# A change to a kernel

A Trainium2 kernel in Tile. Each change is traced through the code before it is run; then its result is given, and at the end why.

## The kernel

This version passes the check below.

~~~python
from contextlib import ExitStack
import numpy as np
import concourse.bass as bass
import concourse.tile as tile
from concourse import mybir
from concourse.bass import ds, ts
from concourse.masks import make_identity
from concourse._compat import with_exitstack
F32 = mybir.dt.float32
BF16 = mybir.dt.bfloat16
I32 = mybir.dt.int32
U32 = mybir.dt.uint32
AF = mybir.ActivationFunctionType
ALU = mybir.AluOpType
AX = mybir.AxisListType
SP = mybir.EngineType.SP
PSUM = bass.MemoryType.PSUM
P = 128
PATCH, STRIDE = 16, 8
NF = PATCH // 2 + 1
EPS = 1e-5
TERMS = list(range(NF)) + [NF + f for f in range(1, NF - 1)]
NT = len(TERMS)
J = STRIDE // 2
BQ, BK, BV, DEC, G1, B1, G2, B2, MB1 = 0, 2, 4, 6, 8, 10, 12, 14, 16
TT = 4
BLK = TT * P
GR = 256
NEXP = 8
ROW = 260
C_COEF = 0
C_TID = C_COEF + J * NT
C_IOTA = C_TID + TT
C_BASE = C_IOTA + NEXP
C_PADT = C_BASE + NEXP
C_N = C_PADT + 2
def sizes(tokens):
    cap = -(-tokens // GR) * GR + GR
    slots = 2 * tokens // GR + NEXP - 1
    return cap, slots
@with_exitstack
def vit_tower_kernel(
    ctx: ExitStack,
    tc: tile.TileContext,
    x: bass.AP,
    cst: bass.AP,
    wtok: bass.AP,
    wqkv: bass.AP,
    vecs: bass.AP,
    w1: bass.AP,
    w2: bass.AP,
    mb2: bass.AP,
    rw: bass.AP,
    ew: bass.AP,
    out: bass.AP,
    PER: int,
    VB: int,
):
    nc = tc.nc
    D = wtok.shape[1]
    C = wtok.shape[0] // (2 * NF)
    H = w1.shape[1]
    E = NEXP
    KD, KH = D // P, H // P
    XC = x.shape[1]
    NBLK = x.shape[0] // P
    TOK = NBLK * BLK
    N2 = BLK // VB // 2
    CAP, SLOTS = sizes(TOK)
    EW = ew.shape[1]
    LASTB = E * CAP // GR
    const = ctx.enter_context(tc.tile_pool(name="const", bufs=1))
    xpool = ctx.enter_context(tc.tile_pool(name="xp", bufs=3))
    dram = ctx.enter_context(tc.tile_pool(name="dram", bufs=1, space=bass.MemoryType.DRAM))
    xreg = dram.tile([E * CAP + GR, ROW], F32, name="xreg")
    def load_x(k):
        xt = xpool.tile([P, XC], F32, name="xt")
        nc.sync.dma_start(out=xt, in_=x[ts(k, P), :])
        return xt
    cs_sb = const.tile([P, cst.shape[1]], F32)
    nc.scalar.dma_start(out=cs_sb, in_=cst)
    wA = const.tile([P, J, D], F32)
    wB = const.tile([P, J, D], F32)
    wM = const.tile([P, J, D], F32)
    with tc.tile_pool(name="prep", bufs=1) as prep:
        wf = prep.tile([P, NT, D], F32)
        wv = wtok.rearrange("(r c) d -> c r d", c=C)
        for h in range(2):
            rows = slice(h * C, (h + 1) * C)
            nc.scalar.dma_start(out=wf[rows, 0:NF, :], in_=wv[:, 0:NF, :])
            nc.scalar.dma_start(out=wf[rows, NF:NT, :], in_=wv[:, NF + 1 : 2 * NF - 1, :])
        odd = prep.tile([P, J, D], F32)
        for j in range(J):
            for par, dst in ((0, wM), (1, odd)):
                for r in range(par, NT, 2):
                    c = C_COEF + j * NT + r
                    if r == par:
                        nc.vector.tensor_scalar(dst[:, j, :], wf[:, r, :], cs_sb[:, c : c + 1], None, ALU.mult)
                    else:
                        nc.vector.scalar_tensor_tensor(
                            dst[:, j, :], wf[:, r, :], cs_sb[:, c : c + 1], dst[:, j, :], ALU.mult, ALU.add
                        )
            nc.vector.scalar_tensor_tensor(wA[:, j, :], wM[:, j, :], 0.5, odd[:, j, :], ALU.mult, ALU.add)
            nc.vector.scalar_tensor_tensor(wB[:, j, :], wM[:, j, :], -0.5, odd[:, j, :], ALU.mult, ALU.add)
    vec = const.tile([P, vecs.shape[1]], F32)
    nc.scalar.dma_start(out=vec, in_=vecs)
    wqkv_sb = const.tile([P, 3, KD, D], F32)
    nc.scalar.dma_start(out=wqkv_sb, in_=wqkv.rearrange("w (k p) d -> p w k d", p=P))
    w1_sb = const.tile([P, KD, H], F32)
    nc.scalar.dma_start(out=w1_sb, in_=w1.rearrange("(k p) h -> p k h", p=P))
    w2_sb = const.tile([P, KH, D], F32)
    nc.scalar.dma_start(out=w2_sb, in_=w2.rearrange("(k p) d -> p k d", p=P))
    rw_sb = const.tile([P, KD, 32], F32)
    nc.gpsimd.memset(rw_sb, 0.0)
    nc.scalar.dma_start(out=rw_sb[:, :, 0:E], in_=rw.rearrange("(k p) e -> p k e", p=P))
    mb2_sb = const.tile([P, D], F32)
    nc.scalar.dma_start(out=mb2_sb, in_=mb2.partition_broadcast(P))
    ident = const.tile([P, P], F32)
    make_identity(nc, ident)
    before = const.tile([P, P], BF16)
    nc.gpsimd.memset(before, 1.0)
    nc.gpsimd.affine_select(
        before, before, pattern=[[1, P]], compare_op=ALU.is_gt, fill=0.0, base=0, channel_multiplier=-1
    )
    every = const.tile([P, P], BF16)
    nc.gpsimd.memset(every, 1.0)
    iota_e = cs_sb[:, C_IOTA : C_IOTA + E]
    starts = cs_sb[:, C_BASE + 1 : C_BASE + E]
    nidx = cs_sb[:, C_N : C_N + SLOTS]
    pad = const.tile([P, 2, ROW], F32)
    nc.gpsimd.memset(pad, 0.0)
    nc.gpsimd.tensor_copy(pad[:, :, D], cs_sb[:, C_PADT : C_PADT + 2])
    nc.gpsimd.memset(pad[:, :, D + 1 : D + 2], -1.0)
    pad_dma = nc.sync.dma_start(out=xreg[E * CAP : E * CAP + GR, :].rearrange("(p i) c -> p i c", i=2), in_=pad)
    tc.add_to_no_dep_group("scatter", pad_dma.ins)
    nc.sync.dma_start(out=out[TOK : TOK + GR, :].rearrange("(p i) d -> p i d", i=2), in_=pad[:, :, 0:D])
    tab = const.tile([P, SLOTS], F32)
    nc.vector.memset(tab, 0.0)
    cur = const.tile([P, E], F32, name="cur0")
    nc.vector.tensor_scalar(cur, cs_sb[:, C_BASE : C_BASE + E], float(GR), None, ALU.mult)
    filled = cs_sb[:, C_BASE : C_BASE + E]
    total = const.tile([P, 1], F32, name="total0")
    nc.vector.memset(total, 0.0)
    ones_e = const.tile([P, E], F32)
    nc.vector.memset(ones_e, 1.0)
    one = ctx.enter_context(tc.tile_pool(name="one", bufs=1))
    two = ctx.enter_context(tc.tile_pool(name="two", bufs=2))
    three = ctx.enter_context(tc.tile_pool(name="three", bufs=3))
    small = ctx.enter_context(tc.tile_pool(name="small", bufs=2))
    p_mm = ctx.enter_context(tc.tile_pool(name="p_mm", bufs=4, space=PSUM))
    p_tm = ctx.enter_context(tc.tile_pool(name="p_tm", bufs=3, space=PSUM))
    p_sm = ctx.enter_context(tc.tile_pool(name="p_sm", bufs=1, space=PSUM))
    def rsqrt(v, name):
        n = v.shape[1]
        half = small.tile([P, n], I32, name=f"{name}_i")
        nc.vector.tensor_scalar(half, v.bitcast(I32), 1, None, ALU.logical_shift_right)
        yi = small.tile([P, n], I32, name=f"{name}_y")
        nc.vector.tensor_scalar(yi, half, -1.0, float(0x5F3759DF), ALU.mult, ALU.add)
        y = yi.bitcast(F32)
        a = small.tile([P, n], F32, name=f"{name}_a")
        for _ in range(3):
            nc.vector.tensor_tensor(a, y, y, ALU.mult)
            nc.vector.scalar_tensor_tensor(a, a, -0.5, v, ALU.mult, ALU.mult)
            nc.vector.scalar_tensor_tensor(y, a, 1.5, y, ALU.add, ALU.mult)
        return y
    def stats(src):
        st = small.tile([P, TT, 6], F32, name="st")
        mv = small.tile([P, TT, 2], F32, name="mv")
        for t in range(TT):
            nc.vector.bn_stats(st[:, t, :], src[:, t, :])
            nc.vector.bn_aggr(mv[:, t, :], st[:, t, :])
        ve = small.tile([P, TT], F32, name="ve")
        nc.vector.tensor_scalar(ve, mv[:, :, 1], EPS, None, ALU.add)
        return mv, rsqrt(ve, "rs")
    def normalize(dst, src, mv, r):
        for t in range(TT):
            nc.vector.tensor_scalar(
                dst[:, t, 0:D], src[:, t, :], mv[:, t, 0:1], r[:, t : t + 1], ALU.subtract, ALU.mult
            )
    def to_features(src, natural, g=None, b=None):
        dst = three.tile([P, KD, BLK], F32, name="hT")
        for k in range(KD):
            ps = p_mm.tile([P, BLK], F32, name="mm")
            for t in range(TT):
                nc.tensor.transpose(ps[:, ts(t, P)], src[:, t, ts(k, P)], ident)
            o, i = dst[:, k, :], ps
            if not natural:
                o = o.rearrange("f (g p a) -> f g a p", g=2, a=2)
                i = ps.rearrange("f (g a p) -> f g a p", g=2, a=2)
            if g is None:
                nc.scalar.copy(o, i)
            else:
                nc.scalar.activation(
                    o, i, AF.Identity, bias=vec[:, b + k : b + k + 1], scale=vec[:, g + k : g + k + 1]
                )
        return dst
    def feature_mm(w, rhs, m):
        ps = p_mm.tile([P, BLK], F32, name="mm")
        for k in range(KD):
            nc.tensor.matmul(ps, lhsT=w[:, k, ts(m, P)], rhs=rhs[:, k, :], start=k == 0, stop=k == KD - 1)
        return ps
    class Block:
        def __init__(self, k):
            self.k = k
        def pairs(self):
            xt = load_x(self.k)
            ev = xt[:, 0 : J * VB * (N2 + 1)].rearrange("q (a n) -> q a n", n=N2 + 1)
            self.odd = xt[:, J * VB * (N2 + 1) :].rearrange("q (j a) -> q j a", j=J)
            od = self.odd.rearrange("q j (v n) -> q (j v) n", n=N2)
            self.dif = two.tile([P, 2, J, VB * N2], F32, name="dif")
            d = self.dif.rearrange("q w j (v n) -> q w (j v) n", n=N2)
            nc.gpsimd.tensor_tensor(d[:, 0], ev[:, :, 0:N2], od, ALU.subtract)
            nc.gpsimd.tensor_tensor(d[:, 1], od, ev[:, :, 1:], ALU.subtract)
        def tokens(self):
            def product(ps, d, g, wt):
                for j in range(J):
                    nc.tensor.matmul(ps, lhsT=d[:, j, ts(g, P)], rhs=wt[:, j, :], start=j == 0, stop=j == J - 1)
            self.h = h = three.tile([P, TT, D], F32, name="h")
            ps = p_tm.tile([P, 2, D], F32, name="tm")
            for g in range(2):
                product(ps[:, g, :], self.odd, g, wM)
            both = two.tile([P, 2, D], F32, name="both")
            nc.scalar.copy(both, ps)
            for g in range(2):
                ps = p_tm.tile([P, 2, D], F32, name="tm")
                product(ps[:, 0, :], self.dif[:, 0], g, wA)
                product(ps[:, 1, :], self.dif[:, 1], g, wB)
                nc.vector.tensor_tensor(
                    h[:, 2 * g : 2 * g + 2, :], ps, both[:, g : g + 1, :].to_broadcast([P, 2, D]), ALU.add
                )
        def norm1(self):
            mv, r1 = stats(self.h)
            v2 = small.tile([P, TT], F32, name="v2")
            nc.vector.tensor_tensor(v2, r1, r1, ALU.mult)
            nc.vector.tensor_tensor(v2, v2, mv[:, :, 1], ALU.mult)
            nc.vector.tensor_scalar(v2, v2, EPS, None, ALU.add)
            r2 = rsqrt(v2, "rt")
            nc.vector.tensor_tensor(r2, r2, r1, ALU.mult)
            self.r1 = small.tile([P, TT], F32, name="r1")
            nc.vector.tensor_copy(self.r1, r1)
            self.shift = small.tile([P, TT], F32, name="shift")
            nc.vector.scalar_tensor_tensor(self.shift, mv[:, :, 0], -1.0, r1, ALU.mult, ALU.mult)
            self.z = two.tile([P, TT, D], F32, name="z")
            normalize(self.z, self.h, mv, r2)
        def features1(self):
            self.hT = to_features(self.z, False, G1, B1)
        def qkv(self, carry):
            hT = self.hT
            ks = one.tile([P, KD, BLK], F32, name="ks")
            self.ret = mem = two.tile([P, KD, BLK], F32, name="mem")
            for m in range(KD):
                at = slice(m, m + 1)
                pk = feature_mm(wqkv_sb[:, 1], hT, m)
                nc.scalar.activation(ks[:, m, :], pk, AF.Identity, bias=vec[:, BK + m : BK + m + 1])
                pv = feature_mm(wqkv_sb[:, 2], hT, m)
                nc.vector.scalar_tensor_tensor(
                    ks[:, m, :], pv, vec[:, BV + m : BV + m + 1], ks[:, m, :], ALU.add, ALU.mult
                )
                nc.vector.tensor_tensor_scan(
                    mem[:, m, :],
                    vec[:, DEC + m : DEC + m + 1].to_broadcast([P, BLK]),
                    ks[:, m, :],
                    0.0 if self.k % PER == 0 else carry[:, at],
                    ALU.mult,
                    ALU.add,
                )
                nc.vector.tensor_copy(carry[:, at], mem[:, m, BLK - 1 : BLK])
                pq = feature_mm(wqkv_sb[:, 0], hT, m)
                nc.vector.scalar_tensor_tensor(
                    mem[:, m, :], pq, vec[:, BQ + m : BQ + m + 1], mem[:, m, :], ALU.add, ALU.mult
                )
        def norm2(self):
            h, x1 = self.h, two.tile([P, TT, D], F32, name="z")
            for g in range(2):
                ps = p_tm.tile([P, 2, D], F32, name="tm")
                for a in range(2):
                    for k in range(KD):
                        cols = self.ret[:, k, g * 2 * P + a : (g + 1) * 2 * P : 2]
                        nc.tensor.transpose(ps[:, a, ts(k, P)], cols, ident)
                for a in range(2):
                    t = 2 * g + a
                    nc.vector.scalar_tensor_tensor(
                        x1[:, t, :], h[:, t, :], self.r1[:, t : t + 1], ps[:, a, :], ALU.mult, ALU.add
                    )
            mv, r = stats(x1)
            for t in range(TT):
                nc.vector.scalar_tensor_tensor(
                    h[:, t, :], x1[:, t, :], self.shift[:, t : t + 1], h[:, t, :], ALU.add, ALU.add
                )
            normalize(x1, x1, mv, r)
            nc.gpsimd.tensor_tensor(h, h, mb2_sb.unsqueeze(1).to_broadcast([P, TT, D]), ALU.add)
            self.z = x1
        def features2(self):
            self.hT = to_features(self.z, True, G2, B2)
        def mlp1(self):
            self.aT = aT = one.tile([P, KH, BLK], F32, name="aT")
            for m in range(KH):
                ps = feature_mm(w1_sb, self.hT, m)
                nc.scalar.activation(aT[:, m, :], ps, AF.Relu, bias=vec[:, MB1 + m : MB1 + m + 1])
        def mlp2(self):
            h, aT = self.h, self.aT
            for t2 in range(TT // 2):
                ps = p_tm.tile([P, 2, D], F32, name="tm")
                for i in range(2):
                    for k in range(KH):
                        nc.tensor.matmul(
                            ps[:, i, :],
                            lhsT=aT[:, k, ts(t2 * 2 + i, P)],
                            rhs=w2_sb[:, k, :],
                            start=k == 0,
                            stop=k == KH - 1,
                        )
                nc.vector.tensor_tensor(h[:, ts(t2, 2), :], ps, h[:, ts(t2, 2), :], ALU.add)
        def norm3(self):
            h = self.h
            self.row = row = two.tile([P, TT, ROW], F32, name="row")
            mv, r = stats(h)
            normalize(row, h, mv, r)
            nc.gpsimd.tensor_tensor(h, h, row[:, :, 0:D], ALU.add)
            dma = nc.sync.dma_start(
                out=out[ts(self.k, BLK), :].rearrange("(g p a) d -> p g (a d)", g=2, a=2),
                in_=h.rearrange("p (g a) d -> p g (a d)", a=2),
            )
            tc.declare_no_dep(dma.ins, group="add", reason="no row of these tokens has been dispatched yet")
        def logits(self):
            tokT = to_features(self.row, True)
            lps = p_sm.tile([P, P], F32, name="sm")
            for k in range(KD):
                for t in range(TT):
                    nc.tensor.matmul(
                        lps[32 * t : 32 * t + 32, :],
                        lhsT=rw_sb[:, k, :],
                        rhs=tokT[:, k, ts(t, P)],
                        start=k == 0,
                        stop=k == KD - 1,
                    )
            lf = one.tile([P, P], F32, name="lf")
            nc.scalar.copy(lf, lps)
            lt = p_sm.tile([P, TT, 32], F32, name="sm")
            nc.tensor.transpose(lt.rearrange("p t e -> p (t e)"), lf, ident)
            self.lg = one.tile([P, TT, E], F32, name="lg")
            nc.vector.tensor_copy(self.lg, lt[:, :, 0:E])
        def route(self):
            nonlocal cur
            lg, row = self.lg, self.row
            mx = one.tile([P, TT, 8], F32, name="mx")
            ix = one.tile([P, TT, 8], U32, name="ix")
            for t in range(TT):
                nc.vector.max(mx[:, t, :], lg[:, t, :])
                nc.vector.max_index(ix[:, t, :], mx[:, t, :], lg[:, t, :])
            ef = one.tile([P, TT, 2], F32, name="ef")
            nc.vector.tensor_copy(ef, ix[:, :, 0:2])
            ex = one.tile([P, TT], F32, name="ex")
            nc.vector.tensor_tensor(ex, mx[:, :, 1], mx[:, :, 0], ALU.subtract)
            nc.scalar.activation(ex, ex, AF.Tanh, scale=0.5)
            wide = [P, TT, 2, E]
            oh = one.tile(wide, BF16, name="oh")
            nc.vector.tensor_tensor(
                oh,
                ef.unsqueeze(3).to_broadcast(wide),
                iota_e.unsqueeze(1).unsqueeze(1).to_broadcast(wide),
                ALU.is_equal,
            )
            ohs = one.tile([P, TT + 1, E], BF16, name="ohs")
            nc.vector.memset(ohs[:, TT, :], 0.0)
            nc.vector.tensor_tensor(ohs[:, 0:TT, :], oh[:, :, 0, :], oh[:, :, 1, :], ALU.add)
            ps = p_sm.tile([P, TT + 1, E], F32, name="sm")
            nc.tensor.matmul(ps, lhsT=before, rhs=ohs, start=True, stop=False)
            for t in range(TT):
                nc.tensor.matmul(
                    ps[:, t + 1 :, :],
                    lhsT=every,
                    rhs=ohs[:, t : t + 1, :].to_broadcast([P, TT - t, E]),
                    start=False,
                    stop=t == TT - 1,
                )
            rows = small.tile([P, TT + 1, E], F32, name="rows")
            nc.vector.tensor_tensor(rows, ps, cur.unsqueeze(1).to_broadcast([P, TT + 1, E]), ALU.add)
            cur = rows[:, TT, :]
            pick = one.tile(wide, F32, name="pick")
            nc.vector.tensor_tensor(pick, oh, rows[:, 0:TT, :].unsqueeze(2).to_broadcast(wide), ALU.mult)
            pf = one.tile([P, TT, 2], F32, name="pf")
            nc.vector.tensor_reduce(pf, pick, AX.X, ALU.add)
            pos = small.tile([P, TT, 2], I32, name="pos")
            nc.vector.tensor_copy(pos, pf)
            nc.vector.tensor_scalar(row[:, :, D + 2], ex, 0.5, 0.5, ALU.mult, ALU.add)
            nc.vector.tensor_scalar(row[:, :, D + 3], ex, -1.0, None, ALU.mult)
            nc.vector.tensor_copy(row[:, :, D + 1], ef[:, :, 0])
            nc.vector.tensor_scalar(row[:, :, D], cs_sb[:, C_TID : C_TID + TT], float(self.k * BLK), None, ALU.add)
            for t in range(TT):
                for i in range(2):
                    dma = nc.gpsimd.indirect_dma_start(
                        out=xreg,
                        out_offset=bass.IndirectOffsetOnAxis(ap=pos[:, t, i : i + 1], axis=0),
                        in_=row[:, t, :],
                        in_offset=None,
                    )
                    tc.declare_no_dep(dma.ins, group="scatter", reason="no row is written twice")
                    tc.declare_no_dep(dma.ins, group="load", reason="a row is read only after it is written")
                    tc.add_to_no_dep_group("scatter", dma.ins)
    def account(lo, hi, past=0.0):
        nonlocal filled, total
        q = small.tile([P, E], F32, name="q")
        nc.vector.tensor_scalar(q, cur, past, 1.0 / GR, ALU.add, ALU.mult)
        nc.vector.tensor_scalar(q, q, -255.0 / 512.0, None, ALU.add)
        nc.vector.tensor_scalar(q, q, 2.0**23, 2.0**23, ALU.add, ALU.subtract)
        new = one.tile([P, E], F32, name="new")
        nc.vector.tensor_tensor(new, q, filled, ALU.subtract)
        upto = one.tile([P, E], F32, name="upto")
        nc.vector.tensor_tensor_scan(upto, ones_e, new, total, ALU.mult, ALU.add)
        first = one.tile([P, E], F32, name="first")
        nc.vector.tensor_tensor(first, upto, new, ALU.subtract)
        w = hi - lo
        wide = [P, w, E]
        def over(a):
            return a.unsqueeze(1).to_broadcast(wide)
        rel = one.tile([P, w, E], F32, name="rel")
        is_in = one.tile([P, w, E], F32, name="is_in")
        nc.vector.tensor_tensor(rel, nidx[:, lo:hi].unsqueeze(2).to_broadcast(wide), over(first), ALU.subtract)
        nc.vector.tensor_tensor(is_in, rel, over(new), ALU.is_lt)
        nc.vector.scalar_tensor_tensor(is_in, rel, 0.0, is_in, ALU.is_ge, ALU.mult)
        nc.vector.tensor_tensor(rel, rel, over(filled), ALU.add)
        nc.vector.scalar_tensor_tensor(rel, rel, -float(LASTB), is_in, ALU.add, ALU.mult)
        found = one.tile([P, w], F32, name="found")
        nc.vector.tensor_reduce(found, rel, AX.X, ALU.add)
        nc.vector.tensor_tensor(tab[:, lo:hi], tab[:, lo:hi], found, ALU.add)
        filled, total = q, upto[:, E - 1 : E]
        keep = small.tile([P, 1], F32, name="keep")
        nc.vector.tensor_copy(keep, total)
        total = keep
    def entries(lo, hi):
        n = hi - lo
        code = one.tile([P, n], F32, name="code")
        nc.vector.tensor_scalar(code, tab[:, lo:hi], float(LASTB), None, ALU.add)
        wide = [P, n, E - 1]
        ge = one.tile(wide, F32, name="ge7")
        nc.vector.tensor_tensor(
            ge, code.unsqueeze(2).to_broadcast(wide), starts.unsqueeze(1).to_broadcast(wide), ALU.is_ge
        )
        ex = small.tile([P, n], F32, name="gexp")
        nc.vector.tensor_reduce(ex, ge, AX.X, ALU.add)
        at = small.tile([P, 2, n], I32, name="at")
        nc.vector.tensor_scalar(at[:, 0, :], code, float(GR), None, ALU.mult)
        nc.vector.tensor_scalar(at[:, 1, :], ex, float(P), None, ALU.mult)
        return [(at, ex, i) for i in range(n)]
    def load_group(entry):
        at, ex, i = entry
        first = nc.values_load(
            at[0:1, 0, i : i + 1],
            engines=[SP],
            min_val=0,
            max_val=E * CAP,
            skip_runtime_bounds_check_because="a row block's number is at most that of the padding's",
        )
        wrow = nc.values_load(
            at[0:1, 1, i : i + 1],
            engines=[SP],
            min_val=0,
            max_val=(E - 1) * P,
            skip_runtime_bounds_check_because="it counts at most E - 1 starts",
        )
        xg = three.tile([P, 2, ROW], F32, name="xg")
        dma = nc.sync.dma_start(out=xg, in_=xreg[ds(first, GR), :].rearrange("(p i) c -> p i c", i=2))
        tc.add_to_no_dep_group("load", dma.ins)
        wg = three.tile([P, EW], F32, name="wg")
        nc.sync.dma_start(out=wg, in_=ew[ds(wrow, P), :])
        return xg, wg, ex[:, i : i + 1]
    def expert(xg, wg, ex):
        gate = small.tile([P, 2], F32, name="gate")
        nc.vector.scalar_tensor_tensor(gate, xg[:, :, D + 1], ex, xg[:, :, D + 3], ALU.is_equal, ALU.mult)
        nc.vector.tensor_tensor(gate, gate, xg[:, :, D + 2], ALU.add)
        tid = small.tile([P, 2], I32, name="tid")
        nc.vector.tensor_copy(tid, xg[:, :, D])
        ps = p_mm.tile([P, KD, GR], F32, name="mm")
        for k in range(KD):
            for i in range(2):
                nc.tensor.transpose(ps[:, k, ts(i, P)], xg[:, i, ts(k, P)], ident)
        xT = two.tile([P, KD, GR], F32, name="xT")
        nc.scalar.copy(xT, ps)
        ps = p_mm.tile([P, KD, GR], F32, name="mm")
        ge = two.tile([P, KD, GR], F32, name="ge")
        for m in range(KD):
            for k in range(KD):
                nc.tensor.matmul(
                    ps[:, m, :], lhsT=wg[:, k * D + m * P : k * D + (m + 1) * P], rhs=xT[:, k, :],
                    start=k == 0, stop=k == KD - 1,
                )
            c = 5 * D + m
            nc.scalar.activation(ge[:, m, :], ps[:, m, :], AF.Gelu, bias=wg[:, c : c + 1])
        ps = p_tm.tile([P, 2, D], F32, name="tm")
        for i in range(2):
            for k in range(KD):
                nc.tensor.matmul(
                    ps[:, i, :], lhsT=ge[:, k, ts(i, P)], rhs=wg[:, (2 + k) * D : (3 + k) * D],
                    start=k == 0, stop=k == KD - 1,
                )
        y = three.tile([P, 2, D], F32, name="y")
        nc.vector.tensor_tensor(y, ps, wg[:, 4 * D : 5 * D].unsqueeze(1).to_broadcast([P, 2, D]), ALU.add)
        first = None
        for i in range(2):
            nc.vector.tensor_scalar(y[:, i, :], y[:, i, :], gate[:, i : i + 1], None, ALU.mult)
            dma = nc.gpsimd.indirect_dma_start(
                out=out,
                out_offset=bass.IndirectOffsetOnAxis(ap=tid[:, i : i + 1], axis=0),
                in_=y[:, i, :],
                in_offset=None,
                compute_op=ALU.add,
            )
            if first is not None:
                tc.declare_no_dep(dma.ins, first, reason="an expert has no token twice")
            first = dma.ins
            tc.add_to_no_dep_group("add", dma.ins)
    ready = []
    loaded = []
    def group():
        if loaded:
            args = loaded.pop(0)
            if ready:
                loaded.append(load_group(ready.pop(0)))
            expert(*args)
    def load_some():
        while ready and len(loaded) < 2:
            loaded.append(load_group(ready.pop(0)))
    listed = 0
    front = back = None
    ahead = Block(0)
    ahead.pairs()
    carry = None
    for k in range(NBLK + 1):
        front, back = (ahead if k < NBLK else None), front
        load_some()
        if front:
            if k % PER == 0:
                carry = one.tile([P, KD], F32, name="carry")
            front.tokens()
            front.norm1()
        if back:
            back.mlp1()
        if k + 1 < NBLK:
            ahead = Block(k + 1)
            ahead.pairs()
        if front:
            front.features1()
        group()
        if front:
            front.qkv(carry)
        if back:
            back.mlp2()
            back.norm3()
        if front:
            front.norm2()
        group()
        if back:
            back.logits()
            back.route()
        group()
        if front:
            front.features2()
        if back:
            done = back.k + 1
            account(max(0, 4 * done - 11), min(4 * done, SLOTS))
            upto = max(0, 4 * done - 7)
            if upto > listed:
                ready += entries(listed, upto)
                listed = upto
        group()
    while loaded or ready:
        load_some()
        group()
    ends = one.tile([P, E], I32, name="ends")
    nc.vector.tensor_copy(ends, cur)
    for e in range(E):
        end = nc.values_load(
            ends[0:1, e : e + 1],
            engines=[SP],
            min_val=0,
            max_val=E * CAP - GR,
            skip_runtime_bounds_check_because="an expert has each token once, and a region one row block more",
        )
        dma = nc.sync.dma_start(out=xreg[ds(end, GR), :].rearrange("(p i) c -> p i c", i=2), in_=pad)
        tc.declare_no_dep(dma.ins, group="scatter", reason="no row is written twice")
        tc.declare_no_dep(dma.ins, group="load", reason="a row is read only after it is written")
        tc.add_to_no_dep_group("scatter", dma.ins)
    account(4 * NBLK - 7, SLOTS, GR - 1.0)
    ready += entries(listed, SLOTS)
    load_some()
    while loaded:
        group()
        load_some()
def _constants(tokens):
    cap, slots = sizes(tokens)
    t = np.arange(PATCH)[:, None]
    f = np.arange(NF)[None, :]
    a = 2 * np.pi * ((t * f) % PATCH) / PATCH
    full = np.concatenate([np.cos(a), -np.sin(a)], axis=1) / np.sqrt(PATCH)
    full = full[:STRIDE, TERMS].copy()
    full[:, 0::2] *= 2
    coef = np.repeat(full.reshape(2, J * NT), P // 2, axis=0)
    p = np.arange(P)[:, None]
    i = np.arange(TT)[None, :]
    tid = i // 2 * 2 * P + 2 * p + i % 2
    ones = np.ones((P, 1))
    e = np.arange(NEXP)[None, :]
    padt = tokens + 2 * p + np.arange(2)[None, :]
    parts = [coef, tid, ones * e, ones * e * (cap // GR), padt, ones * np.arange(slots)[None, :]]
    return np.concatenate(parts, axis=1).astype(np.float32)
def kernel(**inputs):
    import concourse.bacc as bacc
    from concourse.bass_utils import run_bass_kernel_spmd
    a = {k.removeprefix("L0_"): np.asarray(v) for k, v in inputs.items()}
    def columns(v):
        return v.reshape(-1, P).T
    def by_partition(w):
        e, d, f = w.shape
        return w.reshape(e, d // P, P, f).transpose(0, 2, 1, 3).reshape(e, P, d // P * f)
    vecs = [
        columns(a[f"attn_{n}"])
        for n in ("bq", "bk", "bv", "decay", "ln1_g", "ln1_b", "ln2_g", "ln2_b", "b1")
    ]
    B, C, T, V = a["x"].shape
    VB = BLK // (T // STRIDE)
    xs = a["x"].reshape(B, C, T // STRIDE, 2, J, V // VB, VB).transpose(0, 5, 3, 1, 4, 6, 2)
    edge = a["x"][:, :, T - 1].reshape(B, C, V // VB, VB).transpose(0, 2, 1, 3)
    edge = np.broadcast_to(edge[:, :, None, :, None, :, None], (*xs.shape[:-1], 1))
    rows = B * V // VB * P
    even = np.concatenate([xs[..., 0::2], edge], axis=-1).reshape(rows, -1)
    xs = np.concatenate([even, xs[..., 1::2].reshape(rows, -1)], axis=1)
    D = a["tok_W"].shape[0]
    TOK = B * V * (T // STRIDE)
    E = a["ffn_w1"].shape[0]
    ew = np.concatenate(
        [
            by_partition(a["ffn_w1"]),
            by_partition(a["ffn_w2"]),
            np.broadcast_to(a["ffn_b2"][:, None, :], (E, P, D)),
            a["ffn_b1"].reshape(E, D // P, P).transpose(0, 2, 1),
        ],
        axis=2,
    )
    given = {
        "x": xs,
        "cst": _constants(TOK),
        "wtok": a["tok_W"].T,
        "wqkv": np.stack([a["attn_Wq"].T, a["attn_Wk"].T, a["attn_Wv"].T]),
        "vecs": np.concatenate(vecs, axis=1),
        "w1": a["attn_W1"].T,
        "w2": a["attn_W2"].T,
        "mb2": a["attn_b2"],
        "rw": a["ffn_router_w"].T,
        "ew": ew.reshape(E * P, -1),
    }
    nc = bacc.Bacc("TRN2", target_bir_lowering=False, num_devices=1)
    arrays, args = {}, []
    for name, v in given.items():
        arrays[f"in_{name}"] = np.ascontiguousarray(v)
        args.append(nc.dram_tensor(f"in_{name}", v.shape, F32, kind="ExternalInput").ap())
    args.append(nc.dram_tensor("out_0", (TOK + GR, D), F32, kind="ExternalOutput").ap())
    with tile.TileContext(nc) as tc:
        vit_tower_kernel(tc, *args, V // VB, VB)
    r = run_bass_kernel_spmd(nc, [arrays], core_ids=[0])
    return r.results[0]["out_0"][:TOK].reshape(B, TOK // B, D)
~~~

## The check

Each version is built for the chip and then run in the instruction-level simulator with its race detector on. The run must end, and the outputs must be finite and agree with the reference within bounds. A version can fail by a data race, a semaphore race, a deadlock, NaN or inf, wrong values, a read of memory that it has not written, or a refusal by the build. The simulator fills memory that was never written with NaN and refuses most reads of bytes that still belong to an earlier tile. Tile gives a tile its slot at its first write; tiles of one tag take their slots in the order in which the code first writes them, while other ready work may be reordered; a deadlock over slots is found when the kernel is built.

## Change 1, to the kernel above

~~~diff
--- before.py
+++ after.py
@@ -146,6 +146,7 @@
     one = ctx.enter_context(tc.tile_pool(name="one", bufs=1))
     two = ctx.enter_context(tc.tile_pool(name="two", bufs=2))
     three = ctx.enter_context(tc.tile_pool(name="three", bufs=3))
+    four = ctx.enter_context(tc.tile_pool(name="four", bufs=4))
     small = ctx.enter_context(tc.tile_pool(name="small", bufs=2))
     p_mm = ctx.enter_context(tc.tile_pool(name="p_mm", bufs=4, space=PSUM))
     p_tm = ctx.enter_context(tc.tile_pool(name="p_tm", bufs=3, space=PSUM))
@@ -163,15 +164,18 @@
             nc.vector.scalar_tensor_tensor(a, a, -0.5, v, ALU.mult, ALU.mult)
             nc.vector.scalar_tensor_tensor(y, a, 1.5, y, ALU.add, ALU.mult)
         return y
-    def stats(src):
+    def stats(src, twice=False):
         st = small.tile([P, TT, 6], F32, name="st")
         mv = small.tile([P, TT, 2], F32, name="mv")
         for t in range(TT):
             nc.vector.bn_stats(st[:, t, :], src[:, t, :])
             nc.vector.bn_aggr(mv[:, t, :], st[:, t, :])
-        ve = small.tile([P, TT], F32, name="ve")
-        nc.vector.tensor_scalar(ve, mv[:, :, 1], EPS, None, ALU.add)
-        return mv, rsqrt(ve, "rs")
+        n = 2 if twice else 1
+        ve = small.tile([P, n * TT], F32, name=f"ve{n}")
+        nc.vector.tensor_scalar(ve[:, 0:TT], mv[:, :, 1], EPS, None, ALU.add)
+        if twice:
+            nc.vector.tensor_scalar(ve[:, TT:], mv[:, :, 1], 1.0 + EPS, EPS * EPS, ALU.mult, ALU.add)
+        return mv, rsqrt(ve, f"rs{n}")
     def normalize(dst, src, mv, r):
         for t in range(TT):
             nc.vector.tensor_scalar(
@@ -229,19 +233,12 @@
                     h[:, 2 * g : 2 * g + 2, :], ps, both[:, g : g + 1, :].to_broadcast([P, 2, D]), ALU.add
                 )
         def norm1(self):
-            mv, r1 = stats(self.h)
-            v2 = small.tile([P, TT], F32, name="v2")
-            nc.vector.tensor_tensor(v2, r1, r1, ALU.mult)
-            nc.vector.tensor_tensor(v2, v2, mv[:, :, 1], ALU.mult)
-            nc.vector.tensor_scalar(v2, v2, EPS, None, ALU.add)
-            r2 = rsqrt(v2, "rt")
-            nc.vector.tensor_tensor(r2, r2, r1, ALU.mult)
-            self.r1 = small.tile([P, TT], F32, name="r1")
-            nc.vector.tensor_copy(self.r1, r1)
+            mv, r = stats(self.h, True)
+            self.r1 = r[:, 0:TT]
+            self.z = two.tile([P, TT, D], F32, name="z")
+            normalize(self.z, self.h, mv, r[:, TT:])
             self.shift = small.tile([P, TT], F32, name="shift")
-            nc.vector.scalar_tensor_tensor(self.shift, mv[:, :, 0], -1.0, r1, ALU.mult, ALU.mult)
-            self.z = two.tile([P, TT, D], F32, name="z")
-            normalize(self.z, self.h, mv, r2)
+            nc.vector.scalar_tensor_tensor(self.shift, mv[:, :, 0], -1.0, self.r1, ALU.mult, ALU.mult)
         def features1(self):
             self.hT = to_features(self.z, False, G1, B1)
         def qkv(self, carry):
@@ -322,8 +319,10 @@
                 in_=h.rearrange("p (g a) d -> p g (a d)", a=2),
             )
             tc.declare_no_dep(dma.ins, group="add", reason="no row of these tokens has been dispatched yet")
+        def features3(self):
+            self.hT = to_features(self.row, True)
         def logits(self):
-            tokT = to_features(self.row, True)
+            tokT = self.hT
             lps = p_sm.tile([P, P], F32, name="sm")
             for k in range(KD):
                 for t in range(TT):
@@ -462,14 +461,14 @@
         xg = three.tile([P, 2, ROW], F32, name="xg")
         dma = nc.sync.dma_start(out=xg, in_=xreg[ds(first, GR), :].rearrange("(p i) c -> p i c", i=2))
         tc.add_to_no_dep_group("load", dma.ins)
-        wg = three.tile([P, EW], F32, name="wg")
+        wg = four.tile([P, EW], F32, name="wg")
         nc.sync.dma_start(out=wg, in_=ew[ds(wrow, P), :])
         return xg, wg, ex[:, i : i + 1]
-    def expert(xg, wg, ex):
-        gate = small.tile([P, 2], F32, name="gate")
+    def turn(xg, wg, ex):
+        gate = four.tile([P, 2], F32, name="gate")
         nc.vector.scalar_tensor_tensor(gate, xg[:, :, D + 1], ex, xg[:, :, D + 3], ALU.is_equal, ALU.mult)
         nc.vector.tensor_tensor(gate, gate, xg[:, :, D + 2], ALU.add)
-        tid = small.tile([P, 2], I32, name="tid")
+        tid = four.tile([P, 2], I32, name="tid")
         nc.vector.tensor_copy(tid, xg[:, :, D])
         ps = p_mm.tile([P, KD, GR], F32, name="mm")
         for k in range(KD):
@@ -477,6 +476,8 @@
                 nc.tensor.transpose(ps[:, k, ts(i, P)], xg[:, i, ts(k, P)], ident)
         xT = two.tile([P, KD, GR], F32, name="xT")
         nc.scalar.copy(xT, ps)
+        return xT, wg, gate, tid
+    def expert1(xT, wg, gate, tid):
         ps = p_mm.tile([P, KD, GR], F32, name="mm")
         ge = two.tile([P, KD, GR], F32, name="ge")
         for m in range(KD):
@@ -485,8 +486,11 @@
                     ps[:, m, :], lhsT=wg[:, k * D + m * P : k * D + (m + 1) * P], rhs=xT[:, k, :],
                     start=k == 0, stop=k == KD - 1,
                 )
+        for m in range(KD):
             c = 5 * D + m
             nc.scalar.activation(ge[:, m, :], ps[:, m, :], AF.Gelu, bias=wg[:, c : c + 1])
+        return ge, wg, gate, tid
+    def expert2(ge, wg, gate, tid):
         ps = p_tm.tile([P, 2, D], F32, name="tm")
         for i in range(2):
             for k in range(KD):
@@ -494,7 +498,7 @@
                     ps[:, i, :], lhsT=ge[:, k, ts(i, P)], rhs=wg[:, (2 + k) * D : (3 + k) * D],
                     start=k == 0, stop=k == KD - 1,
                 )
-        y = three.tile([P, 2, D], F32, name="y")
+        y = two.tile([P, 2, D], F32, name="y")
         nc.vector.tensor_tensor(y, ps, wg[:, 4 * D : 5 * D].unsqueeze(1).to_broadcast([P, 2, D]), ALU.add)
         first = None
         for i in range(2):
@@ -510,53 +514,53 @@
                 tc.declare_no_dep(dma.ins, first, reason="an expert has no token twice")
             first = dma.ins
             tc.add_to_no_dep_group("add", dma.ins)
-    ready = []
-    loaded = []
-    def group():
-        if loaded:
-            args = loaded.pop(0)
-            if ready:
-                loaded.append(load_group(ready.pop(0)))
-            expert(*args)
+    ready, loaded, turned, half = [], [], [], []
     def load_some():
         while ready and len(loaded) < 2:
             loaded.append(load_group(ready.pop(0)))
+    def group():
+        if half:
+            expert2(*half.pop(0))
+        if turned:
+            half.append(expert1(*turned.pop(0)))
+        if loaded:
+            turned.append(turn(*loaded.pop(0)))
+        load_some()
     listed = 0
+    carry = None
     front = back = None
     ahead = Block(0)
     ahead.pairs()
-    carry = None
-    for k in range(NBLK + 1):
-        front, back = (ahead if k < NBLK else None), front
-        load_some()
+    for k in range(-1, NBLK + 1):
+        if back:
+            back.mlp1()
+        if k + 2 < NBLK:
+            later = Block(k + 2)
+            later.pairs()
         if front:
+            front.features1()
+            group()
             if k % PER == 0:
                 carry = one.tile([P, KD], F32, name="carry")
-            front.tokens()
-            front.norm1()
-        if back:
-            back.mlp1()
-        if k + 1 < NBLK:
-            ahead = Block(k + 1)
-            ahead.pairs()
-        if front:
-            front.features1()
-        group()
-        if front:
             front.qkv(carry)
         if back:
             back.mlp2()
             back.norm3()
         if front:
             front.norm2()
+        if k + 1 < NBLK:
+            ahead.tokens()
+            ahead.norm1()
+        if back:
+            back.features3()
         group()
         if back:
             back.logits()
-            back.route()
-        group()
         if front:
             front.features2()
+        group()
         if back:
+            back.route()
             done = back.k + 1
             account(max(0, 4 * done - 11), min(4 * done, SLOTS))
             upto = max(0, 4 * done - 7)
@@ -564,7 +568,8 @@
                 ready += entries(listed, upto)
                 listed = upto
         group()
-    while loaded or ready:
+        back, front, ahead = front, ahead, later
+    while ready or loaded or turned or half:
         load_some()
         group()
     ends = one.tile([P, E], I32, name="ends")
@@ -584,9 +589,8 @@
     account(4 * NBLK - 7, SLOTS, GR - 1.0)
     ready += entries(listed, SLOTS)
     load_some()
-    while loaded:
+    while ready or loaded or turned or half:
         group()
-        load_some()
 def _constants(tokens):
     cap, slots = sizes(tokens)
     t = np.arange(PATCH)[:, None]
~~~

### Trace

1. The diff, hunk by hunk.
- New pool `four` (bufs=4).
- `stats` gains `twice`: `ve`/`rs` become `ve1`/`rs1_*` and `ve2`/`rs2_*`, with widths 4 and 8.
- `norm1` makes one rsqrt over 8 columns; `self.r1` is now a slice of `rs2_y`.
- `features3` is split from `logits`; `tokT = self.hT`.
- `wg`, `gate`, `tid` move to `four`; `y` goes from 3 slots to 2.
- `expert` is split into `turn`, `expert1`, `expert2`, with the Gelu calls in their own loop.
- The `ready, loaded, turned, half` queues feed a new `group`.
- The main loop starts at k = -1, with a new order and the rotation `back, front, ahead = front, ahead, later`. The line that set `front` to None at the end is removed.
- The two drain loops change.

2. Algebra of `norm1`. The removed code gives r1 = (v+e)^-1/2 and r2 = (v/(v+e)+e)^-1/2 · r1. The product under the root is v + e(v+e) = v(1+e) + e². The new line is `mv[:, :, 1], 1.0 + EPS, EPS * EPS, ALU.mult, ALU.add`, which is the same expression. Both halves of `ve` are written before `rsqrt` reads them. The values agree.

3. Lifetime of `self.r1`. Is `rs2_y` (small, 2 slots) reused too early? It is written in norm1 of block k+1 in trip k and read in norm2 of block k+1 in trip k+1, before `ahead.norm1()` of that trip. At most one older tile is live beside it. `shift` has the same order. Norm2 and norm3 use `rs1_y`, a different tag. Closed.

4. Slots of the block tags in a middle trip k.
- `xt` (3) and `dif` (2): `later.pairs()` makes block k+2's while block k+1's waits for `tokens`. Two are live, and block k's were last read in trip k-1.
- `h` (3): `ahead.tokens()` writes block k+1's h while front's and possibly back's are live, three at most. The next one follows back's last reads.
- `z` (2): x1 of front and z of k+1. x1 ends in `features2`, z in the next `features1`, and the next x1 is after both.
- `hT` (3): features1, features3, features2, with at most two live.
No ring in these.

5. Slots of the group pipeline. `group` runs `expert2`, `expert1`, `turn`, then `load_some` up to 2. After it, half=1, turned=1, loaded=2, so 4 `wg` in 4 slots. The next load comes after `expert2` has been written, which is the oldest wg's last reader. `gate` and `tid` have at most 3 live of 4. `xg` ends in `turn`. `xT` and `ge` have their consumer written before the next producer. `y` with two slots only waits on its add DMAs. Closed.

6. `gexp` and `at` have 2 slots. A steady trip adds 4 entries and has 4 `group` calls, three of them before the next `entries`. By then at most the last entry of the previous tile is unturned, so two tiles suffice. The last call makes one tile for 14 entries (4·NBLK-7 to 4·NBLK+7). Closed.

7. PSUM: the pools are still 4+3+1 = 8 banks. `expert1` writes both m halves of one bank and then reads each by Gelu; each half's `start` flag precedes its own k chain, and the chains are sequential, so no open group is cleared. SBUF: wg grows by 1282·4 = 5128 bytes, `y` gives back 2048, and the rest is small. The total cannot be formed without H.

8. The loop's first trips. Before it: `back` and `front` are None, `ahead` = Block(0). At k=-1, `later` = Block(1), with pairs made; Block(0) gets tokens and norm1. Rotation: back None, front B0, ahead B1. At k=0: later = B2, B0 gets features1, a new carry and qkv, and B1 gets tokens. The first trips are sound.

9. The loop's last trips; write N for NBLK. Does `front` become None at k=N?
- k=N-3: `later` = B(N-1); afterwards ahead = B(N-1).
- k=N-2: `if k + 2 < NBLK` is N < N, false, so `later` keeps B(N-1). `ahead.tokens()` runs for B(N-1). The rotation gives front = B(N-1), ahead = B(N-1).
- k=N-1: front B(N-1) runs normally. The rotation gives back = B(N-1), front = B(N-1).
- k=N: both names hold the same object. `if front:` is true.
No line in the printed loop clears it; the removed `(ahead if k < NBLK else None)` did.

10. What the extra front pass does at k=N. `back.mlp1()` reads the right hT first. `front.features1()` then replaces `self.hT` from `self.z`, which is x1 and is still live. mlp2 and norm3 use h and aT, which are untouched so far. `front.norm2()` alters h only after the out DMA of norm3 in program order, which Tile tracks. `features3` rewrites hT from row, and logits uses that before `features2`. The routed values would stay right, so redundant work alone would not give wrong numbers.

11. The carry in that pass. The host sets rows = B · (V // VB) · P and passes PER = V // VB, so NBLK = B · PER and NBLK % PER = 0. Hence at k=N, `if k % PER == 0: carry = one.tile([P, KD], F32, name="carry")` makes a fresh tile. Then `front.qkv(carry)` runs with `self.k` = N-1. The scan's initial value is `0.0 if self.k % PER == 0 else carry[:, at]`. For PER > 1, (N-1) % PER = PER-1, not zero, so the scan reads `carry[:, 0:1]`. The only writer of this tile, `nc.vector.tensor_copy(carry[:, at], mem[:, m, BLK - 1 : BLK])`, comes after the scan for the same m. Thus the first access to the new tile is a read with no earlier write; in the passing code `front` was None here and no such tile was made.

12. Could PER be 1? The input shapes are not printed. With PER = 1 every scan would start at 0.0 and the `carry` tile would serve nothing; the code keeps it across blocks, resets it by `k % PER` and selects it by `self.k % PER`. That points to PER > 1. With PER = 1 the extra pass would be harmless by step 10.

13. Remaining places. The drains `while ready or loaded or turned or half` end, since each `group` moves every queue forward. The scatter and load order in xreg keeps the same listing bound, 4·done-7. NBLK = 1 would leave `later` undefined for its first rotation, but the routing constants suggest many blocks.

14. Weighing. Steps 2 to 7 show nothing that fails. Step 11 is fixed by program order on any schedule once PER > 1: the last trip replays the last block and reads a carry tile that nobody wrote. The forecast is a read of unwritten memory or of an earlier tile's bytes; a build refusal of the same read is the less likely form.

Verdict before the run: it reads memory that it has not written, or goes out of bounds (chance of passing: 8 in 100).

### Result

The version read memory that it had not written, or went out of bounds.

~~~text
RuntimeError: Attempt to read data for sbuf tensor carry_17942 (id: 2586) accessed memory that's potentially conflicting with
  - carry_13382 (line 544, id: 1929)
~~~

## Trying a fix

Step 11 found this fault, and step 9 its origin: `carry_17942` (id 2586) is the unwritten tile that the replayed pass reads, and `carry_13382` (id 1929) the earlier tile whose bytes still lie there. A repair must make `later` None once no block remains.

~~~diff
--- before.py
+++ after.py
@@ -535,6 +535,6 @@
         if back:
             back.mlp1()
-        if k + 2 < NBLK:
-            later = Block(k + 2)
+        later = Block(k + 2) if k + 2 < NBLK else None
+        if later:
             later.pairs()
         if front:
~~~

Now `ahead` is None after trip NBLK-2 and `front` after trip NBLK-1, so the last trip serves only `back` and makes no carry tile. That trip has three `group` calls instead of four: two precede `entries`, leaving at most two entries of the previous `at` and `gexp` unturned, which two slots hold. The drain takes the rest. What remains is a fault in the last trip or the drain that the stop hid. Chance of passing: 91 in 100.

The patched version passed the check.

The run confirms that the patch cures the fault for the check; it was not run on a chip. The replay is gone, not just the bad read, and the change's order and overlap stay. "A repair must make `later` None" is too strong: clearing `front` at k = NBLK would also end the replay. The same line gives `later` a value for NBLK = 1, which step 13 left open; no run shown tests that.

## Why change 1 failed

The rule comes from the check's statement: a tile gets its slot at its first write, and most reads of bytes that still belong to an earlier tile are refused. Before the change, `(ahead if k < NBLK else None)` kept the last trip from making a `carry`. By the code the replay's values are dead: the output DMA of `norm3` takes `h` before the replayed `norm2` alters it, and routing uses `row`.

On a chip. Only the checker objects to this; by the code and the pages no harm to the result on a chip follows (not run).

The trace in hindsight. Step 11 decided it, on step 9; both hold. The result settles step 12's doubt: with PER = 1 every scan would start at 0.0 and no `carry` would be read, so PER is above 1. The patched version no longer replays the block. Step 7 left the SBUF total open because H is not printed; this version reached the simulator, so the build accepted the space.

To carry over. When a software-pipelined loop is rotated by assignments, run its last trips by hand: a stage name that is no longer cleared replays the last block, and a tile made on the loop index may then be read by a block whose own index skips the initial value.
